# A change to a kernel

A Trainium2 kernel in Tile. Each change is traced through the code before it is run; then its result is given, and at the end why.

## The inputs

From the reference program:

~~~python
kernel_name = 'mk_cond_seq_d1_seqx_r2_a43de0'
~~~

The reference program's inputs, by name, type and shape:

~~~text
x: float32 [16, 512, 512]
cond_1024: float32 [16, 512]
mask_BxSxSx11_ik0: int32 [16, 512, 512, 11]
L0_cond_W_self: float32 [512, 1024]
L0_cond_b_self: float32 [512]
L0_cond_w_bias: float32 [11]
L0_cond_b_bias: float32 []
L0_cond_Wq: float32 [2, 512, 512]
L0_cond_bq: float32 [2, 512]
L0_cond_Wk: float32 [2, 512, 512]
L0_cond_bk: float32 [2, 512]
L0_cond_Wout: float32 [2, 16, 32, 512]
L0_cond_bout: float32 [2, 512]
~~~

## The kernel

This version passes the check below. Parts that the changes do not touch are left out, as marked.

~~~python
from contextlib import ExitStack
import concourse.bass as bass
import concourse.tile as tile
from concourse import mybir
from concourse._compat import with_exitstack
F32 = mybir.dt.float32
I32 = mybir.dt.int32
AF = mybir.ActivationFunctionType
ALU = mybir.AluOpType
AX = mybir.AxisListType
P = 128
NEG = -9000000000000000.0
@with_exitstack
def gat_kernel(
    ctx: ExitStack,
    tc: tile.TileContext,
    xT,
    xn,
    xkvT,
    qT,
    adj,
    wsT,
# ... lines 23 to 33 left out
):
    nc = tc.nc
    B, F, N = xT.shape
    NG, L = adj.shape[3], adj.shape[4]
    H, DH = 16, 32
    C = F // P
    HL = P // DH
    NT = N // P
    BM = B * NG
    S = 2 * NG
    W = H * S
    ND = NG - 1
    WD = H * 2 * ND
    R = P // HL
    HN = (N - NG) // 2
    SCALE = float(1.0 / DH**0.5)
    PSUM = bass.MemoryType.PSUM
    DRAM = bass.MemoryType.DRAM
    const = ctx.enter_context(tc.tile_pool(name="const", bufs=1))
    dram = ctx.enter_context(tc.tile_pool(name="dram", bufs=1, space=DRAM))
    load = ctx.enter_context(tc.tile_pool(name="load", bufs=2))
    sfp = ctx.enter_context(tc.tile_pool(name="sfp", bufs=3))
    msk = ctx.enter_context(tc.tile_pool(name="msk", bufs=2))
    ps_s = ctx.enter_context(tc.tile_pool(name="ps_s", bufs=2, space=PSUM))
    acc = {}
    def bank(name, at=None):
        tag = {} if at is None else {"bufs": 1}
        return acc["pool"].tile([P, 512], F32, tag="acc" if at is None else f"acc{at}", name=name, **tag)
    ctx.enter_context(tc.manual_schedule())
    ws_v = const.tile([P, C, F], F32, name="ws_v")
    ws_s = const.tile([P, 4, 2, F // 2], F32, name="ws_s")
    qw = const.tile([P, C, B], F32, name="qw")
    bo = const.tile([P, C], F32, name="bo")
    wb_sb = const.tile([P, L], F32, name="wb_sb")
    bb_sb = const.tile([P, 1], F32, name="bb_sb")
    kvn = const.tile([P, C, BM], F32, name="kvn")
    g0 = const.tile([P, C, WD], F32, name="g0")
    zero = const.tile([P, HL * 2 * DH], F32, name="zero")
    cq_d = dram.tile([B, H, 2, NG], F32, name="cq_d")
    vw_d = dram.tile([2, C, BM, P], F32, name="vw_d")
    bd_d = dram.tile([C, B, 32, HL, 2, DH], F32, name="bd_d")
    g_d = dram.tile([C * C, P, B - 2, WD // C], F32, name="g_d")
    g1_d = dram.tile([C * C, P, WD // C], F32, name="g1_d")
    nz_d = dram.tile([B, N], F32, name="nz_d")
    xs, xns, rss, adjs, nzs, sfs, cqs, gs, vds = {}, {}, {}, {}, {}, {}, {}, {}, {}
    adds, fulls, wts, outs, held, sf_ps, conds, prods = {}, {}, {}, [], [None] * 3, {}, {}, {}
    sums, parts, us, done = {}, {}, {}, {}
    def behind(one, other):
        if other is not None:
            info = mybir.DependencyInfo(mybir.DependencyClass.Sync, mybir.DependencyReason.DATA)
            tc.add_manual_dep(one.ins, other.ins.name, info, reason="loads in turn")
    def load_x(b, ks=range(C), ins=None):
        if ks[0] == 0:
            xs[b] = load.tile([P, C, N], F32, tag="x", name=f"x{b}", bufs=3)
        at = slice(ks[0], ks[-1] + 1)
        behind(nc.sync.dma_start(xs[b][:, at], xT[b].rearrange("(c p) n -> p c n", p=P)[:, at]), ins)
    def load_xn(b, h, ins=None):
        t = xns[b, h] = load.tile([P, 2, F], F32, tag="xn", name=f"xn{b}_{h}")
        behind(nc.sync.dma_start(t, xn[b].rearrange("(p j) f -> p j f", j=4)[:, 2 * h : 2 * h + 2]), ins)
    def load_adj(b, h, ins=None):
        t = adjs[b, h] = load.tile([P, 2, S * L], I32, tag="adj", name=f"adj{b}_{h}", bufs=3)
        a = adj[b, h * 2 * P : (h + 1) * 2 * P].rearrange("(t p) d m l -> p t (d m l)", p=P)
        behind(nc.sync.dma_start(t, a), ins)
    def load_cq(b):
        cqs[b] = load.tile([P, HL, S], F32, tag="cq", name=f"cq{b}")
        for a in range(HL):
            nc.sync.dma_start(
                cqs[b][bass.ts(a, R)].rearrange("p h m -> p (h m)"),
                cq_d[b : b + 1, bass.ts(a, HL)].rearrange("b h d m -> b (h d m)").partition_broadcast(R),
            )
    def load_keys(b, ks=range(C), ins=None):
        if ks[0] == 0:
            gs[b] = gp.tile([P, C, WD], F32, tag="g", name=f"g{b}")
        src = g1_d if b == 1 else g_d[:, :, b - 2]
        at = slice(C * ks[0], C * (ks[-1] + 1))
        to = gs[b].rearrange("p c (a w) -> p (c a) w", a=C)[:, at]
        behind(nc.sync.dma_start(to, src.rearrange("x p w -> p x w")[:, at]), ins)
    def load_values(b):
        vds[b] = gp.tile([P, HL, 2, DH], F32, tag="vd", name=f"vd{b}", bufs=1)
        for c in range(C):
            nc.sync.dma_start(
                vds[b][bass.ts(c, 32)].rearrange("p e i g -> p (e i g)"), bd_d[c, b].rearrange("r e i g -> r (e i g)")
            )
    def clear_blocks(zero):
        nc.sync.dma_start(
            bd_d.rearrange("c b r e i g -> (c b r) (e i g)").rearrange("(n p) w -> p n w", p=P),
            zero.unsqueeze(1).to_broadcast([P, C * B * 32 // P, HL * 2 * DH]),
        )
    def blocks():
        bb = bd_d.rearrange("c b r e i g -> (c b) r e i g")
        vv = vw_d.rearrange("d c (b m) (e g) -> d (c b) m e g", m=NG, e=HL)
        for e in range(HL):
            for i in range(2):
                j = (e * S) // 32 + i
                for d in range(2):
                    lo = max(e * S + d * NG, 32 * j)
                    hi = min(e * S + (d + 1) * NG, 32 * j + 32)
                    if lo < hi:
                        m, r = lo - e * S - d * NG, lo - 32 * j
                        nc.sync.dma_start(bb[:, r : r + hi - lo, e, i], vv[d, :, m : m + hi - lo, e])
    def row_sum(b, j):
        if j == 0:
            rss[b] = msk.tile([P, 4], F32, tag="rs", name=f"rs{b}")
        t = xns[b, j // 2]
        nc.scalar.activation(t[:, j % 2], t[:, j % 2], AF.Identity, accum_out=rss[b][:, j : j + 1])
    def row_mask(b, queue=nc.sync):
        t = msk.tile([P, 4], F32, tag="nz4", name=f"nz4_{b}")
        nc.gpsimd.tensor_scalar(t, rss[b], 0.0, 0.0, ALU.is_equal, ALU.is_equal)
        queue.dma_start(nz_d[b].rearrange("(p j) -> p j", j=4), t)
    def load_nz(b, ins=None):
        nzs[b] = load.tile([P, N], F32, tag="nz", name=f"nz{b}")
        behind(nc.sync.dma_start(nzs[b], nz_d[b : b + 1].partition_broadcast(P)), ins)
    def row_sums(b):
        t = rss[b] = load.tile([P, 2, F], F32, tag="xn", name=f"rx{b}")[:, 0]
        nc.gpsimd.tensor_add(t, xs[b][:, 0], xs[b][:, 1])
        for k in range(2, C):
            nc.gpsimd.tensor_add(t, t, xs[b][:, k])
    def row_flags(b):
        ps = bank(f"ps_nz{b}")
        nc.tensor.matmul(ps[:, :N], ones, rss[b], start=True, stop=True)
        nzs[b] = load.tile([P, N], F32, tag="nz", name=f"nz{b}")
        nc.vector.tensor_scalar(nzs[b], ps[:, :N], 0.0, None, ALU.not_equal)
    def self_feat(b, f, h, parts=((0, range(C)), (1, range(C)))):
        lo, hi = max(NG, h * N // 2), (h + 1) * N // 2
        for i, ks in parts:
            if (i, ks[0]) == (0, 0):
                if (f, h) == (0, 0):
                    new_self(b)
                held[0] = bank(f"ps_sf{b}_{f}{h}", 3 if (f, h) == (1, 1) else None)
            for k in ks:
                for a in range(HL):
                    nc.tensor.matmul(
                        held[0][bass.ts(a, R), i * N // 2 : i * N // 2 + hi - lo],
                        ws_v[:, k, bass.ds((2 * f + i) * P + a * R, R)], xs[b][:, k, lo:hi],
                        start=(k == 0), stop=(k == C - 1),
                    )
            if (i, ks[-1]) == (1, C - 1):
                sf_ps[b, f, h] = held[0]
    def self_copy(b, f, h):
        lo, hi = max(NG, h * N // 2), (h + 1) * N // 2
        ps = sf_ps.pop((b, f, h))
        for i in range(2):
            nc.vector.scalar_tensor_tensor(
                sfs[b][:, 2 * f + i, lo:hi], nzs[b][:, lo:hi], qw[:, 2 * f + i, b : b + 1],
                ps[:, i * N // 2 : i * N // 2 + hi - lo], ALU.mult, ALU.add,
            )
    def weight_sums():
        (a11, a12), (a21, a22) = [[ws_v[:, 2 * j : 2 * j + 2, bass.ts(i, F // 2)] for j in range(2)] for i in range(2)]
        s1, s2, s3, s4 = (ws_s[:, i] for i in range(4))
        nc.gpsimd.tensor_add(s1, a21, a22)
        nc.gpsimd.tensor_sub(s2, s1, a11)
        nc.gpsimd.tensor_sub(s3, a11, a21)
        nc.gpsimd.tensor_sub(s4, a12, s2)
    def half(l):
        return slice(NG + l * HN, NG + (l + 1) * HN)
    def x_block(b, j, l):
        return xs[b][:, 2 * j : 2 * j + 2, half(l)]
    def x_sum(b, n):
        t = sums[b, n] = xsum.tile([P, 2, HN], F32, tag=f"t{n}", name=f"t{b}_{n}")
        one, two = {
            1: lambda: (x_block(b, 0, 1), x_block(b, 0, 0)),
            2: lambda: (x_block(b, 1, 1), sums[b, 1]),
            3: lambda: (x_block(b, 1, 1), x_block(b, 0, 1)),
            4: lambda: (x_block(b, 1, 0), sums[b, 2]),
        }[n]()
        nc.gpsimd.tensor_sub(t, one, two)
    def product(b, n):
        w, x = {
            1: ((0, 0), lambda: x_block(b, 0, 0)),
            2: ((0, 1), lambda: x_block(b, 1, 0)),
            3: (3, lambda: x_block(b, 1, 1)),
            4: ((1, 1), lambda: sums[b, 4]),
            5: (0, lambda: sums[b, 1]),
            6: (1, lambda: sums[b, 2]),
            7: (2, lambda: sums[b, 3]),
        }[n]
        x = x()
        if n == 1:
            parts[b, "a"] = [bank(f"ps_a{b}_{i}", i) for i in range(2)]
        if n == 2:
            parts[b, "d"] = bank(f"ps_d{b}", 2)
        if n == 5:
            parts[b, "c"] = bank(f"ps_c{b}", 3)
        for i in range(2):
            for k in range(2):
                for a in range(HL):
                    at = i * P + a * R
                    if isinstance(w, tuple):
                        lhs = ws_v[:, 2 * w[1] + k, bass.ds(w[0] * F // 2 + at, R)]
                    else:
                        lhs = ws_s[:, w, k, bass.ds(at, R)]
                    if n in (2, 3, 5):
                        to = parts[b, "d" if n == 2 else "c"][bass.ts(a, R), bass.ts(i, HN)]
                        start = k == 0 if n == 2 else (n, i, k) == (5, 0, 0)
                        stop = k == 1 if n == 2 else (n, i, k) == (3, 1, 1)
                    else:
                        to = parts[b, "a"][i][bass.ts(a, R), :HN]
                        start, stop = (n, k) == (1, 0), (n, k) == (4, 1)
                    nc.tensor.matmul(to, lhs, x[:, k], start=start, stop=stop, skip_group_check=n != 2)
    def partial(b, n, f, l, to=None):
        if to is None:
            to = us[b, n] = xsum.tile([P, 2, HN], F32, tag=f"u{n}", name=f"u{b}_{n}")
        for i in range(2):
            done["partial"] = nc.vector.scalar_tensor_tensor(
                to[:, i], nzs[b][:, half(l)], qw[:, 2 * f + i, b : b + 1], parts[b, "a"][i][:, :HN],
                ALU.mult, ALU.add,
            )
    def block(b, f, l):
        return sfs[b][:, 2 * f : 2 * f + 2, half(l)]
    def joined(b, n, key, f, l):
        nc.vector.tensor_add(
            block(b, f, l), parts[b, key][:, : 2 * HN].rearrange("p (i n) -> p i n", i=2), us.pop((b, n))
        )
    def new_self(b):
        sfs[b] = sfp.tile([P, C, N], F32, tag="sf", name=f"sf{b}")
        nc.scalar.copy(sfs[b][:, :, :NG], kvn[:, :, bass.ts(b, NG)])
    def mask_mul(b, h):
        a = adjs[b, h].rearrange("p t (m l) -> p (t m) l", l=L)
        p = prods[b, h] = (msk if h == 0 or b == 0 else xsum).tile(
            [P, 2 * S, L + 1], F32, tag="prod", name=f"prod{b}_{h}", bufs=1
        )
        if b == 0:
            nc.scalar.copy(p[:, :, :L], a)
            nc.gpsimd.tensor_mul(p[:, :, :L], p[:, :, :L], wb_sb.unsqueeze(1).to_broadcast([P, 2 * S, L]))
        else:
            for l in range(L):
                nc.scalar.activation(p[:, :, l], a[:, :, l], AF.Identity, scale=wb_sb[:, l : l + 1])
    def mask_count(b, h):
        a = adjs[b, h]
        cond = msk.tile([P, 2 * S], F32, tag="cond", name=f"cond{b}_{h}")
        nc.vector.tensor_reduce(cond, a.rearrange("p t (m l) -> p (t m) l", l=L), AX.X, ALU.add)
        nc.gpsimd.tensor_scalar(prods[b, h][:, :, L], cond, 0.0, NEG, ALU.is_le, ALU.mult)
    def mask_sum(b, h):
        add = conds[b, h] = msk.tile([P, 2 * S], F32, tag="add", name=f"add{b}_{h}")
        done["masks"] = nc.vector.tensor_reduce(add, prods.pop((b, h)), AX.X, ALU.add)
        adds[b, h] = msk.tile([P, 2, HL, S], F32, tag="both", name=f"both{b}_{h}")
    def mask_spread(b, h, quarters=range(4)):
        add = conds[b, h]
        for a in quarters:
            for g in range(HL):
                r = bass.ts(g, R)
                nc.scalar.copy(adds[b, h][bass.ts(a, R), :, g], add[r].rearrange("p (t m) -> p t m", t=2))
    def full_add(b, nt):
        f = fulls[b, nt] = msk.tile([P, H * S], F32, tag="full", name=f"full{b}_{nt}").rearrange(
            "p (g h m) -> p g h m", g=HL, m=S
        )
        shape = [P, HL, HL, S]
        nc.gpsimd.tensor_add(
            f, cqs[b].unsqueeze(1).to_broadcast(shape),
            adds[b, nt // 2][:, nt % 2].unsqueeze(2).to_broadcast(shape),
        )
    def scores(b, nt, g, bank, ks=range(C)):
        keys = gs[b].rearrange("p c (a w) -> p c a w", a=HL)
        whole = len(ks) == C
        for j in range(2):
            for k in ks:
                for a in range(HL):
                    nc.tensor.matmul(
                        bank[bass.ts(a, R), bass.ts(j, WD // HL)],
                        sfs[b][:, k, bass.ds(nt * P + (2 * g + j) * R, R)], keys[:, k, a],
                        start=(k == 0 and (whole or j == 0)), stop=(k == C - 1 and (whole or j == 1)),
                    )
    def softmax_view(f):
        return f.rearrange("p (a g) h (d m) -> p a (g h d) m", a=2, m=NG)
    full = [P, 2, H, NG]
    def weigh(b, nt, ps, between=None):
        f = softmax_view(fulls.pop((b, nt)))
        nc.vector.tensor_add(
            f[:, :, :, 1:], ps[:, :, : WD // 2].rearrange("p g (h m) -> p g h m", m=ND), f[:, :, :, 1:]
        )
        mx = ps[:, 0, WD // 2 : WD // 2 + 2 * H].rearrange("p (g h) -> p g h", g=2)
        nc.vector.tensor_reduce(mx, f, AX.X, ALU.max)
        if between is not None:
            between()
        s = soft.tile(full, F32, tag="s", name=f"s{b}_{nt}", bufs=3)
        nc.vector.tensor_sub(s, f, mx.unsqueeze(3).to_broadcast(full))
        return s
    def expo(s):
        sw = s.rearrange("p a h m -> p (a h m)")
        done["exp"] = nc.scalar.activation(sw, sw, AF.Exp)
    def weigh_half(b, nt, bank, s, a):
        f = softmax_view(fulls[b, nt])[:, a]
        nc.vector.tensor_add(
            f[:, :, 1:], bank[:, : WD // 2].rearrange("p (h m) -> p h m", m=ND), f[:, :, 1:]
        )
        mx = bank[:, WD // 2 : WD // 2 + H]
        nc.vector.tensor_reduce(mx, f, AX.X, ALU.max)
        nc.vector.tensor_sub(s[:, a], f, mx.unsqueeze(2).to_broadcast([P, H, NG]))
        nc.scalar.activation(s[:, a], s[:, a], AF.Exp)
    def normal_half(b, nt, s, a, engine):
        sm = soft.tile([P, H], F32, tag="smh", name=f"sm{b}_{nt}{a}")
        nc.vector.tensor_reduce(sm, s[:, a], AX.X, ALU.add)
        nc.vector.reciprocal(sm, sm)
        engine.tensor_mul(s[:, a], s[:, a], sm.unsqueeze(2).to_broadcast([P, H, NG]))
    def turn_half(b, nt, s, a):
        nc.vector.transpose(
            wts[b][:, nt, bass.ts(a, W // 2)], s[:, a].rearrange("p h m -> p (h m)")
        )
    def normal(b, nt, s):
        sm = soft.tile([P, 2, H], F32, tag="sm", name=f"sm{b}_{nt}")
        nc.vector.tensor_reduce(sm, s, AX.X, ALU.add)
        nc.vector.reciprocal(sm, sm)
        done["normal"] = nc.gpsimd.tensor_mul(s, s, sm.unsqueeze(3).to_broadcast(full))
    def turn(b, nt, s):
        if nt == 0:
            wts[b] = work.tile([P, NT, W], F32, tag="wt", name=f"wt{b}")
        nc.vector.transpose(wts[b][:, nt], s.rearrange("p a h m -> p (a h m)"))
    def attend(b, banks, tiles=slice(0, NT), start=True, stop=True):
        wt = wts[b][:, tiles].rearrange("p t (g w) -> p (t g) w", g=HL)
        for i in range(2):
            for e in range(HL):
                j = e * S // 32 + i
                for a in range(HL):
                    r = bass.ts(a, R)
                    nc.tensor.matmul(
                        banks[a][bass.ts(e, DH)].rearrange("p (t n) -> p t n", n=32),
                        vds[b][r, e, i], wt[r, :, bass.ts(j, 32)],
                        start=start and i == 0, stop=stop and i == 1,
                    )
    def finish(b, o, banks):
        for c in range(C):
            add = nc.vector.tensor_add(o[:, c], banks[c], sfs[b][:, c])
            if c == 0:
                done["add"] = add
        for c in range(C):
            relu = nc.scalar.activation(o[:, c], o[:, c], AF.Relu, bias=bo[:, c : c + 1])
            if c == 0:
                done["relu"] = relu
    def residual(b, c, o):
        nc.gpsimd.tensor_add(o[:, c], o[:, c], xs[b][:, c])
        outs.append((b, c, o))
    def store():
        for b, c, o in outs:
            nc.sync.dma_start(out[b, bass.ts(c, P)], o[:, c])
        outs.clear()
    with tc.tile_pool(name="setup", bufs=1) as sp, tc.tile_pool(name="ps_acc", bufs=4, space=PSUM) as acc["pool"]:
        wq_sb = sp.tile([P, 2, C, F], F32, name="wq_sb")
        wo_sb = sp.tile([P, 2, C, F], F32, name="wo_sb")
        khD = sp.tile([P, 2 * C, B * ND], F32, name="khD")
        kvT = sp.tile([P, C, BM], F32, name="kvT")
        q_sb = sp.tile([P, C, B], F32, name="q_sb")
        sel = sp.tile([P, B], F32, name="sel")
        bs_sb = sp.tile([P, C], F32, name="bs_sb")
        bk_sb = sp.tile([P, 2, C], F32, name="bk_sb")
        bq_sb = sp.tile([P, 2, C], F32, name="bq_sb")
        bo_sb = sp.tile([P, 2, C], F32, name="bo_sb")
        bqw = sp.tile([P, 2, C], F32, name="bqw")
        bqbd = sp.tile([P, 2, C, DH], F32, name="bqbd")
        ones = sp.tile([P, P], F32, name="ones")
        br_sb = sp.tile([P, F], F32, name="br_sb")
        ws_q = load.tile([P, C, F], F32, tag="x", name="ws_q", bufs=3)
        wk_sb = [sfp.tile([P, C, F], F32, tag="sf", name=f"wk{d}") for d in range(2)]
        with tc.tile_pool(name="setup_k", bufs=1) as sk:
            xkv = sk.tile([P, C, BM], F32, name="xkv")
            nzk = sk.tile([P, BM], F32, name="nzk")
            rsk = sk.tile([P, BM], F32, name="rsk")
            nc.vector.memset(ones, 1.0)
            ps_q = ps_s.tile([P, 2, 512], F32, tag="s", name="ps_q4")
# ... lines 392 to 403 left out
            def rows(sb, src, queue=nc.sync):
                queue.dma_start(sb, src.rearrange("(c p) f -> p c f", p=P))
            def kv_rows(k, queue=nc.sync):
                rows(xkv[:, k : k + 1], xkvT[bass.ts(k, P)])
                rows(ws_v[:, k : k + 1], wsT[bass.ts(k, P)], queue)
# ... lines 409 to 435 left out
            def kv_terms(fc, k):
                for a in range(HL):
                    nc.tensor.matmul(
                        kv_ps[fc][bass.ts(a, R), :BM], ws_v[:, k, bass.ds(fc * P + a * R, R)], xkv[:, k],
                        start=(k == 0), stop=(k == C - 1),
                    )
# ... lines 442 to 448 left out
            q4 = sk.tile([P, F], F32, name="q4")
# ... lines 450 to 454 left out
            ps = ps_s.tile([P, 2, 512], F32, tag="s", name="ps_q")
# ... lines 456 to 466 left out
            for fc in range(C):
                qp = sk.tile([P, B, NG], F32, tag="qp", name=f"qp{fc}", bufs=4)
# ... lines 469 to 478 left out
            def key_rows(d, jc):
# ... lines 480 to 487 left out
                kh0 = msk.tile([P, B], F32, tag="kh0", name=f"kh0{d}{jc}", bufs=4)
# ... lines 489 to 494 left out
            def bias_terms(d, c):
                t = msk.tile([P, H * S], F32, tag="full", name=f"bqt{d}{c}")[:, :F]
                nc.vector.scalar_tensor_tensor(
                    t, wq_sb[:, d, c], 1.0, br_sb, ALU.mult, ALU.mult, accum_out=bqw[:, d, c : c + 1],
                )
            def biases():
                nc.vector.tensor_add(bqw, bqw, bq_sb)
                for hl in range(HL):
                    nc.vector.tensor_scalar(
                        bqbd[bass.ts(hl, DH), :, :, hl], bqw[bass.ts(hl, DH)], SCALE, None, ALU.mult
                    )
                nc.vector.tensor_add(bo, bo_sb[:, 0], bo_sb[:, 1])
                nc.vector.tensor_add(bo, bo, bs_sb)
        with tc.tile_pool(name="setup_g", bufs=4) as sg:
            def bias_scores(d):
# ... lines 510 to 515 left out
                if d == 0:
                    stages["c"] = load.tile([P, 2, F], F32, tag="xn", name="c")
# ... lines 518 to 529 left out
            def values(t, ds, k):
# ... lines 531 to 540 left out
                if k == C - 1:
                    v = msk.tile([P, H * S], F32, tag="full", name=f"v{t}{ds[0]}")[:, :F]
# ... lines 543 to 549 left out
            HB = B // 2
            def keys(runs):
                pairs = [ps_s.tile([P, 2, 512], F32, tag="s", name=f"ps_g{runs[0]}{i}") for i in range(2)]
# ... lines 553 to 563 left out
                for fc, hg, d, lo, hi in runs:
                    n = (hi - lo) * HB * ND
                    if (fc, hg) not in stages:
                        stages[fc, hg] = sg.tile([P, B, HL, 2, ND], F32, tag="st", name=f"st{fc}{hg}")
# ... lines 568 to 584 left out
            def self_step(b, f, h, i, k):
                self_feat(b, f, h, ((i, (k,)),))
                if (i, k) == (1, C - 1):
                    self_copy(b, f, h)
# ... lines 589 to 610 left out
            rest = [(d, hg) for hg in range(C) for d in range(2)]
            first = None
            for n, runs in enumerate(bursts):
                for i in range(len(rest)):
                    if i < (4 if n == 0 else 1) or any(fc == 0 and (d, hg) == rest[0] for fc, hg, d, _, _ in runs):
                        key_rows(*rest.pop(0))
                keys(runs)
                if rest:
                    for d in range(2):
                        bias_terms(d, n)
                    continue
                first = n if first is None else first
                for kind in plan[n - first] if n - first < len(plan) else ():
                    f, args = steps[kind].pop(0)
                    f(*args)
# ... lines 626 to 633 left out
                    row_sums(1)
                if n == 13:
                    weight_sums()
                if 10 < n < 15:
                    mask_spread(0, 0, (n - 11,))
                if n == 15:
                    mask_mul(0, 1)
# ... lines 641 to 644 left out
    acc["pool"] = ctx.enter_context(tc.tile_pool(name="ps_loop", bufs=1, space=PSUM))
    soft = ctx.enter_context(tc.tile_pool(name="soft", bufs=2))
    gp = ctx.enter_context(tc.tile_pool(name="gp", bufs=2))
    work = ctx.enter_context(tc.tile_pool(name="work", bufs=2))
    xsum = ctx.enter_context(tc.tile_pool(name="xsum", bufs=1))
    ident = ctx.enter_context(tc.tile_pool(name="one", bufs=1)).tile([P, P], F32, name="ident")
    gs[0] = g0
    with tc.manual_schedule():
        load_keys(1)
        def put_self(banks, lo, hi, q):
            nc.tensor.matmul(
                banks[q][:, : (hi - lo) * P], ident, biased[:, q, lo * P : hi * P], start=True, stop=False
            )
        prev = None
        o = None
        banks = None
        for b in range(B):
            more = b + 1 < B
            if b == 1:
                nc.gpsimd.memset(ident, 0.0)
                nc.gpsimd.affine_select(
                    out=ident, in_=ident, pattern=[[-1, P]], compare_op=ALU.not_equal, fill=1.0,
                    base=0, channel_multiplier=1,
                )
            for nt in range(NT):
                last = not more
                final = last and nt == NT - 1
                store()
                if b == 0 and nt == 1:
                    load_adj(1, 0)
                    load_cq(1)
# ... lines 676 to 678 left out
                    load_xn(2, 1)
                if b == 0 and nt == 2:
                    blocks()
                if nt == 2 and last or nt == 3 and b == 0:
                    load_values(b)
                if final:
                    ps = [bank(f"ps_s{b}_{nt}{g}", g) for g in range(2)]
                else:
                    pair = ps_s.tile([P, 2, 512], F32, tag="s", name=f"ps_s{b}_{nt}")
                    ps = [pair[:, g] for g in range(2)]
                s = None
                if nt == 0:
                    if b == 0:
                        for g in range(2):
                            scores(b, nt, g, ps[g])
                        mask_sum(b, 1)
                    else:
                        mask_mul(b, 1)
                        product(b, 4)
                        for g in range(2):
                            scores(b, nt, g, ps[g], range(2))
                        normal(*prev)
                        partial(b, 4, 1, 0, block(b, 1, 0))
                        if more:
                            load_x(b + 1, range(2), done["exp"])
                            load_x(b + 1, range(2, C), done["partial"])
                        for g in range(2):
                            scores(b, nt, g, ps[g], range(2, C))
                        if more:
                            row_mask(b + 1)
# ... lines 709 to 711 left out
                        mask_sum(b, 1)
                        if more:
                            load_adj(b + 1, 0, done["masks"])
                    mask_spread(b, 1, (0, 1))
                    if last:
                        biased = work.tile([P, C, N], F32, tag="o", name="biased")
                        for c in (2, 3):
                            nc.scalar.activation(biased[:, c], sfs[b][:, c], AF.Identity, bias=bo[:, c : c + 1])
                    s = weigh(b, nt, pair)
                    expo(s)
                    mask_spread(b, 1, (2, 3))
                    if prev is not None:
                        turn(*prev)
                    full_add(b, 1)
                    if more:
                        x_sum(b + 1, 1)
                    else:
                        for c in (2, 3):
                            nc.gpsimd.tensor_add(biased[:, c, N - P :], biased[:, c, N - P :], xs[b][:, c, N - P :])
                if nt == 1:
                    if b > 0:
                        joined(b, 2, "c", 0, 1)
                    if b > 0 and more:
                        load_nz(b + 1, done["exp"])
                        load_cq(b + 1)
                    normal(*prev)
                    if b > 0 and more:
                        load_adj(b + 1, 1, done["normal"])
                    if b == 0:
                        self_feat(0, 1, 1)
                    for g in range(2):
                        scores(b, nt, g, ps[g])
                    if b == 0:
                        self_copy(0, 1, 1)
                    if last:
                        for c in (0, 1):
                            nc.scalar.activation(biased[:, c], sfs[b][:, c], AF.Identity, bias=bo[:, c : c + 1])
                    s = weigh(b, nt, pair)
                    expo(s)
# ... lines 751 to 755 left out
                    if last:
                        for c in (0, 1):
                            nc.gpsimd.tensor_add(biased[:, c], biased[:, c], xs[b][:, c])
                if nt == 2:
                    if more:
                        mask_mul(b + 1, 0)
                    else:
                        full_add(b, NT - 1)
                    if b > 0:
                        banks = [bank(f"ps_o{b - 1}_{q}", q) for q in range(4)]
                        attend(b - 1, banks)
                        o = work.tile([P, C, N], F32, tag="o", name=f"o{b - 1}")
                        finish(b - 1, o, banks)
                        if b + 2 < B:
                            load_xn(b + 2, 0, done["add"])
                            load_xn(b + 2, 1, done["relu"])
                    normal(*prev)
                    for g in range(2):
                        scores(b, nt, g, ps[g])
                    if more:
                        product(b + 1, 1)
                        product(b + 1, 2)
                    s = weigh(b, nt, pair, (lambda: partial(b + 1, 1, 0, 0)) if more else None)
                    expo(s)
                    turn(*prev)
                    if b > 0 and more:
                        load_keys(b + 1, range(2), done["exp"])
                    if more:
                        full_add(b, NT - 1)
                    if b > 0:
                        for c in (0, 1):
                            residual(b - 1, c, o)
                if nt == 3 and more:
                    mask_count(b + 1, 0)
                    product(b + 1, 6)
# ... lines 791 to 799 left out
                    if b > 0:
                        load_keys(b + 1, range(2, C), done["masks"])
                    mask_spread(b + 1, 0)
                    for g in range(2):
# ... lines 804 to 815 left out
                if final:
                    normal(*prev)
                    o_last = gp.tile([P, C, WD], F32, tag="g", name=f"o{b}")[:, :, :N]
                    pair = ps_s.tile([P, 2, 512], F32, tag="s", name=f"ps_o{b}_0")
                    most = [pair[:, q] for q in range(2)]
                    most += [bank(f"ps_o{b}_{q}", q) for q in (2, 3)]
                    for g in range(2):
                        scores(b, nt, g, ps[g])
                    for q in range(4):
                        put_self(most, 0, NT - 1, q)
                    s = soft.tile(full, F32, tag="s", name=f"s{b}_{nt}", bufs=3)
                    weigh_half(b, nt, ps[0], s, 0)
# ... lines 828 to 839 left out
        pair = ps_s.tile([P, 2, 512], F32, tag="s", name=f"ps_o{b}_0_2")
        rest = [pair[:, q] for q in range(2)]
        rest += [bank(f"ps_o{b}_{q}_2", q - 2) for q in (2, 3)]
        for lo, hi, banks in ((0, NT - 1, most), (NT - 1, NT, rest)):
            if banks is rest:
                for q in range(4):
                    put_self(rest, lo, hi, q)
            attend(b, [t[:, : (hi - lo) * P] for t in banks], slice(lo, hi), False)
        def end(lo, hi, banks, q):
            ns = slice(lo * P, hi * P)
            nc.vector.tensor_max(o_last[:, q, ns], banks[q][:, : (hi - lo) * P], xs[b][:, q, ns])
        def send(c, lo, hi):
            nc.sync.dma_start(out_b[:, c : c + 2, lo * P : hi * P], o_last[:, c : c + 2, lo * P : hi * P])
        for q in range(2):
            end(0, NT - 1, most, q)
        send(0, 0, NT - 1)
        for q in (2, 3):
            w = (NT - 1) * P
            nc.scalar.activation(o_last[:, q, :w], most[q][:, :w], AF.Relu)
        for n in (2, 3):
            ns = slice(0, (NT - 1) * P)
            nc.gpsimd.tensor_add(o_last[:, n, ns], o_last[:, n, ns], xs[b][:, n, ns])
        send(2, 0, NT - 1)
        for q in range(4):
            end(NT - 1, NT, rest, q)
            if q % 2:
                send(q - 1, NT - 1, NT)
def kernel(**inputs):
    import numpy as np
# ... lines 869 to 872 left out
    mask = given["mask_BxSxSx11_ik0"]
    w = {k[len("L0_cond_"):]: v for k, v in given.items() if k.startswith("L0_cond_")}
    B, N, F = x.shape
    NG = 20
    def chunked(a):
        return np.moveaxis(a.reshape(*a.shape[:-1], F // P, P), -1, 0)
    host = {
        "xT": x.transpose(0, 2, 1),
        "xn": x,
        "xkvT": x[:, :NG].reshape(B * NG, F).T,
        "qT": chunked(given["cond_1024"]).transpose(0, 2, 1),
        "adj": np.stack([mask[:, :, :NG], mask[:, :NG].transpose(0, 2, 1, 3)], axis=2),
        "wsT": w["W_self"].T,
        "b_self": chunked(w["b_self"]),
# ... lines 887 to 898 left out
    for name, a in host.items():
        a = np.ascontiguousarray(a)
        arrays[f"in_{name}"] = a
        args.append(nc.dram_tensor(f"in_{name}", a.shape, mybir.dt.from_np(a.dtype), kind="ExternalInput").ap())
    args.append(nc.dram_tensor("out_T", (B, F, N), F32, kind="ExternalOutput").ap())
# ... lines 904 to 908 left out
~~~

## The check

Each version is built for the chip and then run in the instruction-level simulator with its race detector on. The run must end, and the outputs must be finite and agree with the reference within bounds. A version can fail by a data race, a semaphore race, a deadlock, NaN or inf, wrong values, a read of memory that it has not written, or a refusal by the build. The simulator fills memory that was never written with NaN and refuses most reads of bytes that still belong to an earlier tile. Tile gives a tile its slot at its first write; tiles of one tag take their slots in the order in which the code first writes them, while other ready work may be reordered; a deadlock over slots is found when the kernel is built.

## Change 1, to the kernel above

~~~diff
--- before.py
+++ after.py
@@ -45,6 +45,10 @@
     ND = NG - 1
     WD = H * 2 * ND
     R = P // HL
+    HA = 2
+    RA = P // HA
+    HH = H // HA
+    WA = WD // HA
     HN = (N - NG) // 2
     SCALE = float(1.0 / DH**0.5)
     PSUM = bass.MemoryType.PSUM
@@ -95,11 +99,11 @@
         a = adj[b, h * 2 * P : (h + 1) * 2 * P].rearrange("(t p) d m l -> p t (d m l)", p=P)
         behind(nc.sync.dma_start(t, a), ins)
     def load_cq(b):
-        cqs[b] = load.tile([P, HL, S], F32, tag="cq", name=f"cq{b}")
-        for a in range(HL):
+        cqs[b] = load.tile([P, HH, S], F32, tag="cq", name=f"cq{b}")
+        for a in range(HA):
             nc.sync.dma_start(
-                cqs[b][bass.ts(a, R)].rearrange("p h m -> p (h m)"),
-                cq_d[b : b + 1, bass.ts(a, HL)].rearrange("b h d m -> b (h d m)").partition_broadcast(R),
+                cqs[b][bass.ts(a, RA)].rearrange("p h m -> p (h m)"),
+                cq_d[b : b + 1, bass.ts(a, HH)].rearrange("b h d m -> b (h d m)").partition_broadcast(RA),
             )
     def load_keys(b, ks=range(C), ins=None):
         if ks[0] == 0:
@@ -109,10 +113,11 @@
         to = gs[b].rearrange("p c (a w) -> p (c a) w", a=C)[:, at]
         behind(nc.sync.dma_start(to, src.rearrange("x p w -> p x w")[:, at]), ins)
     def load_values(b):
-        vds[b] = gp.tile([P, HL, 2, DH], F32, tag="vd", name=f"vd{b}", bufs=1)
-        for c in range(C):
+        vds[b] = gp.tile([P, HA, HL, 2, DH], F32, tag="vd", name=f"vd{b}", bufs=1)
+        for q in range(HL):
             nc.sync.dma_start(
-                vds[b][bass.ts(c, 32)].rearrange("p e i g -> p (e i g)"), bd_d[c, b].rearrange("r e i g -> r (e i g)")
+                vds[b][bass.ts(q, 32)].rearrange("p c e i g -> p c (e i g)"),
+                bd_d[bass.ts(q // HA, HA), b].rearrange("c r e i g -> r c (e i g)"),
             )
     def clear_blocks(zero):
         nc.sync.dma_start(
@@ -161,10 +166,10 @@
                     new_self(b)
                 held[0] = bank(f"ps_sf{b}_{f}{h}", 3 if (f, h) == (1, 1) else None)
             for k in ks:
-                for a in range(HL):
+                for a in range(HA):
                     nc.tensor.matmul(
-                        held[0][bass.ts(a, R), i * N // 2 : i * N // 2 + hi - lo],
-                        ws_v[:, k, bass.ds((2 * f + i) * P + a * R, R)], xs[b][:, k, lo:hi],
+                        held[0][bass.ts(a, RA), i * N // 2 : i * N // 2 + hi - lo],
+                        ws_v[:, k, bass.ds((2 * f + i) * P + a * RA, RA)], xs[b][:, k, lo:hi],
                         start=(k == 0), stop=(k == C - 1),
                     )
             if (i, ks[-1]) == (1, C - 1):
@@ -216,18 +221,18 @@
             parts[b, "c"] = bank(f"ps_c{b}", 3)
         for i in range(2):
             for k in range(2):
-                for a in range(HL):
-                    at = i * P + a * R
+                for a in range(HA):
+                    at = i * P + a * RA
                     if isinstance(w, tuple):
-                        lhs = ws_v[:, 2 * w[1] + k, bass.ds(w[0] * F // 2 + at, R)]
+                        lhs = ws_v[:, 2 * w[1] + k, bass.ds(w[0] * F // 2 + at, RA)]
                     else:
-                        lhs = ws_s[:, w, k, bass.ds(at, R)]
+                        lhs = ws_s[:, w, k, bass.ds(at, RA)]
                     if n in (2, 3, 5):
-                        to = parts[b, "d" if n == 2 else "c"][bass.ts(a, R), bass.ts(i, HN)]
+                        to = parts[b, "d" if n == 2 else "c"][bass.ts(a, RA), bass.ts(i, HN)]
                         start = k == 0 if n == 2 else (n, i, k) == (5, 0, 0)
                         stop = k == 1 if n == 2 else (n, i, k) == (3, 1, 1)
                     else:
-                        to = parts[b, "a"][i][bass.ts(a, R), :HN]
+                        to = parts[b, "a"][i][bass.ts(a, RA), :HN]
                         start, stop = (n, k) == (1, 0), (n, k) == (4, 1)
                     nc.tensor.matmul(to, lhs, x[:, k], start=start, stop=stop, skip_group_check=n != 2)
     def partial(b, n, f, l, to=None):
@@ -266,42 +271,40 @@
     def mask_sum(b, h):
         add = conds[b, h] = msk.tile([P, 2 * S], F32, tag="add", name=f"add{b}_{h}")
         done["masks"] = nc.vector.tensor_reduce(add, prods.pop((b, h)), AX.X, ALU.add)
-        adds[b, h] = msk.tile([P, 2, HL, S], F32, tag="both", name=f"both{b}_{h}")
-    def mask_spread(b, h, quarters=range(4)):
+        adds[b, h] = msk.tile([P, 2, HA, S], F32, tag="both", name=f"both{b}_{h}")
+    def mask_spread(b, h, halves=range(HA)):
         add = conds[b, h]
-        for a in quarters:
-            for g in range(HL):
-                r = bass.ts(g, R)
-                nc.scalar.copy(adds[b, h][bass.ts(a, R), :, g], add[r].rearrange("p (t m) -> p t m", t=2))
+        for a in halves:
+            for g in range(HA):
+                nc.scalar.copy(
+                    adds[b, h][bass.ts(a, RA), :, g], add[bass.ts(g, RA)].rearrange("p (t m) -> p t m", t=2)
+                )
     def full_add(b, nt):
         f = fulls[b, nt] = msk.tile([P, H * S], F32, tag="full", name=f"full{b}_{nt}").rearrange(
-            "p (g h m) -> p g h m", g=HL, m=S
+            "p (g h m) -> p g h m", g=HA, m=S
         )
-        shape = [P, HL, HL, S]
+        shape = [P, HA, HH, S]
         nc.gpsimd.tensor_add(
             f, cqs[b].unsqueeze(1).to_broadcast(shape),
             adds[b, nt // 2][:, nt % 2].unsqueeze(2).to_broadcast(shape),
         )
     def scores(b, nt, g, bank, ks=range(C)):
-        keys = gs[b].rearrange("p c (a w) -> p c a w", a=HL)
-        whole = len(ks) == C
-        for j in range(2):
-            for k in ks:
-                for a in range(HL):
-                    nc.tensor.matmul(
-                        bank[bass.ts(a, R), bass.ts(j, WD // HL)],
-                        sfs[b][:, k, bass.ds(nt * P + (2 * g + j) * R, R)], keys[:, k, a],
-                        start=(k == 0 and (whole or j == 0)), stop=(k == C - 1 and (whole or j == 1)),
-                    )
+        keys = gs[b].rearrange("p c (a w) -> p c a w", a=HA)
+        for k in ks:
+            for a in range(HA):
+                nc.tensor.matmul(
+                    bank[bass.ts(a, RA), :WA], sfs[b][:, k, bass.ds(nt * P + g * RA, RA)], keys[:, k, a],
+                    start=(k == 0), stop=(k == C - 1),
+                )
     def softmax_view(f):
-        return f.rearrange("p (a g) h (d m) -> p a (g h d) m", a=2, m=NG)
+        return f.rearrange("p g h (d m) -> p g (h d) m", m=NG)
     full = [P, 2, H, NG]
     def weigh(b, nt, ps, between=None):
         f = softmax_view(fulls.pop((b, nt)))
         nc.vector.tensor_add(
-            f[:, :, :, 1:], ps[:, :, : WD // 2].rearrange("p g (h m) -> p g h m", m=ND), f[:, :, :, 1:]
+            f[:, :, :, 1:], ps[:, :, :WA].rearrange("p g (h m) -> p g h m", m=ND), f[:, :, :, 1:]
         )
-        mx = ps[:, 0, WD // 2 : WD // 2 + 2 * H].rearrange("p (g h) -> p g h", g=2)
+        mx = ps[:, 0, WA : WA + 2 * H].rearrange("p (g h) -> p g h", g=2)
         nc.vector.tensor_reduce(mx, f, AX.X, ALU.max)
         if between is not None:
             between()
@@ -314,9 +317,9 @@
     def weigh_half(b, nt, bank, s, a):
         f = softmax_view(fulls[b, nt])[:, a]
         nc.vector.tensor_add(
-            f[:, :, 1:], bank[:, : WD // 2].rearrange("p (h m) -> p h m", m=ND), f[:, :, 1:]
+            f[:, :, 1:], bank[:, :WA].rearrange("p (h m) -> p h m", m=ND), f[:, :, 1:]
         )
-        mx = bank[:, WD // 2 : WD // 2 + H]
+        mx = bank[:, WA : WA + H]
         nc.vector.tensor_reduce(mx, f, AX.X, ALU.max)
         nc.vector.tensor_sub(s[:, a], f, mx.unsqueeze(2).to_broadcast([P, H, NG]))
         nc.scalar.activation(s[:, a], s[:, a], AF.Exp)
@@ -339,21 +342,27 @@
             wts[b] = work.tile([P, NT, W], F32, tag="wt", name=f"wt{b}")
         nc.vector.transpose(wts[b][:, nt], s.rearrange("p a h m -> p (a h m)"))
     def attend(b, banks, tiles=slice(0, NT), start=True, stop=True):
-        wt = wts[b][:, tiles].rearrange("p t (g w) -> p (t g) w", g=HL)
-        for i in range(2):
-            for e in range(HL):
-                j = e * S // 32 + i
-                for a in range(HL):
-                    r = bass.ts(a, R)
-                    nc.tensor.matmul(
-                        banks[a][bass.ts(e, DH)].rearrange("p (t n) -> p t n", n=32),
-                        vds[b][r, e, i], wt[r, :, bass.ts(j, 32)],
-                        start=start and i == 0, stop=stop and i == 1,
-                    )
+        wt = wts[b][:, tiles].rearrange("p t (g w) -> p (t g) w", g=HA)
+        w = wt.shape[1] * 32
+        for c in range(HA):
+            for i in range(2):
+                for e in range(HL):
+                    j = (c * HL + e) * S // 32 + i
+                    for q in range(HL):
+                        r = bass.ts(q, 32)
+                        nc.tensor.matmul(
+                            banks[q][bass.ts(e, DH), bass.ts(c, w)].rearrange("p (t n) -> p t n", n=32),
+                            vds[b][r, c, e, i], wt[r, :, bass.ts(j, 32)],
+                            start=start and i == 0, stop=stop and i == 1, skip_group_check=True,
+                        )
+    def turned(t, q, c=slice(0, HA), lo=0, hi=NT):
+        a, h = q // HA, q % HA
+        return t.rearrange("p (a c) (t h n) -> p a c t h n", a=HA, h=HA, n=32)[:, a, c, HA * lo : HA * hi, h]
     def finish(b, o, banks):
-        for c in range(C):
-            add = nc.vector.tensor_add(o[:, c], banks[c], sfs[b][:, c])
-            if c == 0:
+        for q in range(C):
+            of = banks[q].rearrange("p (c t n) -> p c t n", c=HA, n=32)
+            add = nc.vector.tensor_add(turned(o, q), of, turned(sfs[b], q))
+            if q == 0:
                 done["add"] = add
         for c in range(C):
             relu = nc.scalar.activation(o[:, c], o[:, c], AF.Relu, bias=bo[:, c : c + 1])
@@ -634,7 +643,7 @@
                     row_sums(1)
                 if n == 13:
                     weight_sums()
-                if 10 < n < 15:
+                if 10 < n < 13:
                     mask_spread(0, 0, (n - 11,))
                 if n == 15:
                     mask_mul(0, 1)
@@ -652,9 +661,12 @@
     with tc.manual_schedule():
         load_keys(1)
         def put_self(banks, lo, hi, q):
-            nc.tensor.matmul(
-                banks[q][:, : (hi - lo) * P], ident, biased[:, q, lo * P : hi * P], start=True, stop=False
-            )
+            w = (hi - lo) * HA * 32
+            for c in range(HA):
+                nc.tensor.matmul(
+                    banks[q][:, bass.ts(c, w)].rearrange("p (t n) -> p t n", n=32), ident,
+                    turned(biased, q, c, lo, hi), start=(c == 0), stop=False, skip_group_check=True,
+                )
         prev = None
         o = None
         banks = None
@@ -712,14 +724,14 @@
                         mask_sum(b, 1)
                         if more:
                             load_adj(b + 1, 0, done["masks"])
-                    mask_spread(b, 1, (0, 1))
+                    mask_spread(b, 1, (0,))
                     if last:
                         biased = work.tile([P, C, N], F32, tag="o", name="biased")
                         for c in (2, 3):
                             nc.scalar.activation(biased[:, c], sfs[b][:, c], AF.Identity, bias=bo[:, c : c + 1])
                     s = weigh(b, nt, pair)
                     expo(s)
-                    mask_spread(b, 1, (2, 3))
+                    mask_spread(b, 1, (1,))
                     if prev is not None:
                         turn(*prev)
                     full_add(b, 1)
@@ -846,8 +858,9 @@
                     put_self(rest, lo, hi, q)
             attend(b, [t[:, : (hi - lo) * P] for t in banks], slice(lo, hi), False)
         def end(lo, hi, banks, q):
-            ns = slice(lo * P, hi * P)
-            nc.vector.tensor_max(o_last[:, q, ns], banks[q][:, : (hi - lo) * P], xs[b][:, q, ns])
+            of = banks[q][:, : (hi - lo) * P].rearrange("p (c t n) -> p c t n", c=HA, n=32)
+            to, x = (turned(t, q, lo=lo, hi=hi) for t in (o_last, xs[b]))
+            nc.vector.tensor_max(to, of, x)
         def send(c, lo, hi):
             nc.sync.dma_start(out_b[:, c : c + 2, lo * P : hi * P], o_last[:, c : c + 2, lo * P : hi * P])
         for q in range(2):
@@ -855,7 +868,9 @@
         send(0, 0, NT - 1)
         for q in (2, 3):
             w = (NT - 1) * P
-            nc.scalar.activation(o_last[:, q, :w], most[q][:, :w], AF.Relu)
+            nc.scalar.activation(
+                turned(o_last, q, hi=NT - 1), most[q][:, :w].rearrange("p (c t n) -> p c t n", c=HA, n=32), AF.Relu
+            )
         for n in (2, 3):
             ns = slice(0, (NT - 1) * P)
             nc.gpsimd.tensor_add(o_last[:, n, ns], o_last[:, n, ns], xs[b][:, n, ns])
~~~

### Trace

1. Hunks in order.
 - Constants: `HA`=2, `RA`=64, `HH`=8, `WA`=304 (H=16, S=40, WD=608).
 - `load_cq`: `cq` tile [P,8,40], two DMAs.
 - `load_values`: `vd` tile [P,2,4,2,32], four DMAs from `bd_d`.
 - `self_feat`, `product`: 64-partition outputs in the `acc` banks.
 - `mask_sum`, `mask_spread`, `full_add`: `both` [P,2,2,40]; `f` viewed 2×8×40.
 - `scores`, `softmax_view`, `weigh`, `weigh_half`: two head halves, one run of 304 columns.
 - `attend`, new `turned`, `finish`: bank q, column half c.
 - Setup loop `10 < n < 13`; `put_self`; the two spread calls; `end`; the final Relu.

2. Sizes. `C = F // P`, four banks and WD // C = 152 fit F=512, so C=4; HL=4, R=32. `biased[:, q, lo * P : hi * P]` and 512-column output banks fit N=512, NT=4, HN=246.

3. Scores. `bank[bass.ts(a, RA), :WA]` receives `sfs[b][:, k, bass.ds(nt * P + g * RA, RA)]` as 64 stationary columns and `keys[:, k, a]` as 304 moving columns. First trip nt=0, g=0, a=0: rows 0..63, partitions 0..63, columns 0..303. Last, nt=3, g=1, a=1: rows 448..511, partitions 64..127. Are the 304 columns heads 8a..8a+7 in order (h, d, m)? `load_keys` fills four contiguous runs of 152, one per four-head group, and `sg.tile([P, B, HL, 2, ND]` orders each as h, d, m. Two adjacent runs therefore make eight heads in order. The lines of `keys` that fill the stages are left out, but the old readers needed the same four runs.

4. Accumulation in `scores`. At nt=0 for b>0 it is called with `range(2)`, then `range(2, C)`. Only k=0 starts, once per a, and the two a's write different quadrants. The Trainium skill's PSUM page says that a starting matmul clears written bits over the bank and the quadrants written; the clear for a=1 touches partitions 64..127 only. Later k's find their bits set and add. The old split at j is no longer needed, because one run of columns has one start. The split is sound.

5. Softmax operands. `f` is [P,2,8,40]; `"p g h (d m) -> p g (h d) m"` gives [P,2,16,20], strides 40 and 20 merging. `ps[:, :, :WA]` becomes [P,2,16,19], matching `f[:, :, :, 1:]`. `mx` occupies columns 304..335 of bank g=0, the same place as before, since WD // 2 = 304. In `weigh_half` it is 304..319.

6. Mask and bias additions. Partition a*64+r of the score tile holds row g*64+r for heads 8a..8a+7. `mask_spread` copies `add[bass.ts(g, RA)]` to `adds[b, h][bass.ts(a, RA), :, g]`: [64,2,40] on both sides. The four (a,g) trips write the whole tile. `cqs` partitions 64a..64a+63 hold heads 8a..8a+7 from `cq_d[b : b + 1, bass.ts(a, HH)]`. `full_add` broadcasts [P,1,8,40] and [P,2,1,40] to [P,2,8,40], three free dims, as in the earlier instruction. Are all spreads still called? Setup: n=11 gives half 0, n=12 gives half 1. Loop: `(0,)` then `(1,)`, both before `full_add(b, NT - 1)`. `full_add(b, 1)` reads `adds[b, 0]`, so the second half's position is harmless there.

7. Turned weights. `turn` transposes 32×32 blocks inside each quadrant q. With q = 2a+h, quadrant q holds rows nt*128+g*64+h*32+n for half a. In `attend`, `"p t (g w) -> p (t g) w"` with g=2 gives [P,8,320] and w=256. For c=0, e=0: columns 0..39, blocks j=0,1. For c=0, e=3: start 120, blocks 3,4. For c=1, e=0: start 160, blocks 5,6. For c=1, e=3: start 280, blocks 8,9, ending at 320. Since 160 = 5·32, offsets inside the blocks repeat those `blocks()` writes with `r = lo - 32 * j`.

8. Values. Quadrant q needs chunks 2(q//2)+c. `bd_d[bass.ts(q // HA, HA), b]` gives chunks 0,1 for q=0,1 and 2,3 for q=2,3; both sides are [32,2,256] with a contiguous last dim. The destination takes partitions from dim 0 only. `vd` keeps one slot and four DMAs, so the waits on `attend` keep their form.

9. Could the starts in `attend` destroy sums? Order is c, i, e, q. For c=0 both i trips finish before c=1 begins. The start at c=1, i=0 clears bits over bank q × quadrant e, columns of c=0 included, but not data; no later matmul touches c=0. Then i=1 adds onto c=1. Each bank q receives only row tile q, so the page's row-tile collision does not arise. Normal batches hold.

10. The last batch uses `start=False`. `put_self` for q starts only at c=0, over all 128 partitions; c=1 finds clear bits and overwrites. For `most`, w = 3·2·32 = 192 and `attend` computes 6·32 = 192. For `rest` both are 64. All four columns of e then have set bits, so both c halves accumulate. The order of `put_self` before `attend` on TensorE is program order, and the page says PSUM writes land in issue order. A suspicion that c=1 adds to stale contents ends with the c=0 clear covering the whole bank.

11. `turned`. For [P,4,512], `(t h n)` with h=2, n=32 gives t=8 strides of 64: row = 64t+32h+n, with t = 2nt+g, agreeing with step 7. `finish` views the bank as [P,2,8,32] against the same shape. Four q's cover all chunks and rows before the Relu and `residual` read `o[:, c]`. Three free dims and one PSUM input per VectorE add are kept.

12. Tail. q=0,1 have a=0 and cover chunks 0,1, which carry x throughout `biased`; `end(0, NT - 1, most, q)` takes t 0..5, and `send(0, ...)` follows both. q=2,3 cover chunks 2,3, which carry x only in the last 128 columns. They get Relu and then the x addition over 384 columns. `end(NT - 1, NT, rest, q)` takes t 6..7; sends after q=1 and q=3 have both halves. All `biased` chunks are written at nt=0 and nt=1. Any chunk swap would have shown here; none does.

13. `self_feat` and `product`. Weight columns ds(at,64) land on partitions 64a, last start 64, end 128. In n=5, (5,0,0) starts for each a, clearing both its quadrants; i=1 columns overwrite on clear bits. The d bank restarts only after its i=0 pair ended. `a` banks start at (1,0), per i. Nothing narrows.

14. Space: `cq` +640 B ×2, `both` −640 B ×2, `vd` +1024 B after setup. Net zero in setup and 1 KiB in the loop; the full total cannot be formed from the printed lines. Banks and tags are unchanged.

15. Left-out lines around the last scores (804 to 815, 828 to 839) call printed helpers whose half index still means the row half g; they are not guessed at further. No fault was met. The riskiest new access is `put_self` at c=1 without a start, closed by `start=(c == 0)` clearing the bank first. The forecast is a pass, with the unseen space total and builder checks as remaining doubt.

Verdict before the run: it passes the check (chance of passing: 86 in 100).

### Result

The version passed the check. It also gave the right result on a Trainium2 chip.

## Why change 1 passed

A near version failed with a data race:

~~~text
PsumBankConflict: PSUM bank conflict (core 0): PE WRITE(ps_o0_1_1481) and the earlier PE WRITE(ps_o0_1_1481) both use PSUM bank 6, partitions 0-31, and nothing orders them: the earlier instruction is PE instruction #704 and engine PE is only synchronized with PE instructions through #670. PSUM collision: two Tensor Engine matmuls from different row tiles (stationary operands at SBUF partitions 32 and 0, tiling mode 32x32) write the same PSUM bank quadrant (partitions 0-31 and 0-31) without ordering. The PE array runs different row tiles of one tiling mode concurrently; on trn2 this is NRT error 1004 (PSUM_COLLISION) at 4 or more fp32 columns per matmul and silently wrong sums at 1-2 columns. [cut]
~~~

From that version to this one (the hunks that bear on the fault; 4 others are left out):

~~~diff
--- before.py
+++ after.py
@@ -342,26 +342,26 @@
             wts[b] = work.tile([P, NT, W], F32, tag="wt", name=f"wt{b}")
         nc.vector.transpose(wts[b][:, nt], s.rearrange("p a h m -> p (a h m)"))
-    def attend(b, banks, tiles=slice(0, NT), start=True, stop=True, turns=range(HA)):
+    def attend(b, banks, tiles=slice(0, NT), start=True, stop=True):
         wt = wts[b][:, tiles].rearrange("p t (g w) -> p (t g) w", g=HA)
-        for turned in turns:
-            ahead = done.get("attend") if turned else None
+        w = wt.shape[1] * 32
+        for c in range(HA):
             for i in range(2):
                 for e in range(HL):
+                    j = (c * HL + e) * S // 32 + i
                     for q in range(HL):
-                        a, half = q // HA, q % HA
-                        c = half ^ turned
                         r = bass.ts(q, 32)
-                        j = (c * HL + e) * S // 32 + i
-                        done["attend"] = nc.tensor.matmul(
-                            banks[HA * a + c][bass.ts(e, DH)].rearrange("p (t h n) -> p t h n", h=HA, n=32)[:, :, half],
+                        nc.tensor.matmul(
+                            banks[q][bass.ts(e, DH), bass.ts(c, w)].rearrange("p (t n) -> p t n", n=32),
                             vds[b][r, c, e, i], wt[r, :, bass.ts(j, 32)],
-                            start=start and i == 0, stop=stop and i == 1,
+                            start=start and i == 0, stop=stop and i == 1, skip_group_check=True,
                         )
-                        behind(done["attend"], ahead)
-                        ahead = None
+    def turned(t, q, c=slice(0, HA), lo=0, hi=NT):
+        a, h = q // HA, q % HA
+        return t.rearrange("p (a c) (t h n) -> p a c t h n", a=HA, h=HA, n=32)[:, a, c, HA * lo : HA * hi, h]
     def finish(b, o, banks):
-        for c in range(C):
-            add = nc.vector.tensor_add(o[:, c], banks[c], sfs[b][:, c])
-            if c == 0:
+        for q in range(C):
+            of = banks[q].rearrange("p (c t n) -> p c t n", c=HA, n=32)
+            add = nc.vector.tensor_add(turned(o, q), of, turned(sfs[b], q))
+            if q == 0:
                 done["add"] = add
         for c in range(C):
@@ -773,7 +776,5 @@
                     if b > 0:
                         banks = [bank(f"ps_o{b - 1}_{q}", q) for q in range(4)]
-                        attend(b - 1, banks, turns=(0,))
-                        scores(b, nt, 0, ps[0])
-                        attend(b - 1, banks, turns=(1,))
+                        attend(b - 1, banks)
                         o = work.tile([P, C, N], F32, tag="o", name=f"o{b - 1}")
                         finish(b - 1, o, banks)
~~~

The change was most likely to break in `attend`. Stationary operands still start at partitions 0, 32, 64 and 96 (`r = bass.ts(q, 32)`), but each quadrant q now carries one row half of one head half. A layout that keeps each output chunk in its own bank needs two quadrants to write one bank. The near version did that: `c = half ^ turned` with `banks[HA * a + c]` sends q=0 to bank 0 when `turned` is 0 and q=1 to bank 0 when it is 1. Between the two turns its printed lines have one dependency, `behind(done["attend"], ahead)`, on the first matmul of the second turn. The simulator reported stationary operands at partitions 32 and 0 writing partitions 0-31 of one bank, with PE synchronized only through #670 while the earlier write was #704, so that dependency did not order the reported pair; the printed lines do not show why.

The passing version writes `banks[q][bass.ts(e, DH), bass.ts(c, w)]`: a bank belongs to one row tile within `attend`, and `turned` puts chunks and rows back when the bank is read. The deciding rule, that different row tiles of one tiling mode may not write one bank quadrant unordered, is in the message and on the Trainium skill's PSUM page. Sums survive because c=0 finishes before c=1 starts, and `put_self` starts only at `c == 0`.

The trace in hindsight. Step 9 decided it: "Each bank q receives only row tile q, so the page's row-tile collision does not arise." Steps 9 and 10 also close the start-flag risk for normal batches and the last batch. Step 15 set aside left-out lines, step 3 leaned on unseen lines of `keys`, and step 14 left the space total open; the pass settles the build and the values. Step 10's full-row `put_self` matmuls followed by 32-row ones in the same bank rest on TensorE order; the pass shows the checker accepts it, and the chip run gave the right result.

To carry over. When a change re-maps which 32-partition row tiles feed a matmul output, list for each PSUM bank and quadrant the stationary start partitions that write it; on trn2 two different ones of one tiling mode need ordering beyond the queue's, and one per bank needs none.
